# A change to a kernel

A Trainium2 kernel in raw Bass. Each change is traced through the code before it is run; then its result is given, and at the end why.

## The inputs

From the reference program:

~~~python
kernel_name = 'mk_flamingo_gated_d4_seqx_r4_42fd64'
~~~

The reference program's inputs, by name, type and shape:

~~~text
x: float32 [2, 1024, 256]
ctx_768: float32 [2, 77, 192]
mask_BxS2_bk0: bool [2, 77]
g_xattn: float32 [4]
g_ffn: float32 [4]
L0_xattn_ln1_g: float32 [256]
L0_xattn_ln1_b: float32 [256]
L0_xattn_ln2_g: float32 [192]
L0_xattn_ln2_b: float32 [192]
L0_xattn_Wq: float32 [256, 256]
L0_xattn_bq: float32 [256]
L0_xattn_Wk: float32 [192, 256]
L0_xattn_bk: float32 [256]
L0_xattn_Wv: float32 [192, 256]
L0_xattn_bv: float32 [256]
L0_xattn_Wo: float32 [256, 256]
L0_xattn_bo: float32 [256]
L0_ffn_gate_w: float32 [8, 256]
L0_ffn_gate_bias: float32 [8]
L0_ffn_Wu: float32 [8, 1024, 256]
L0_ffn_bu: float32 [8, 1024]
L0_ffn_Wd: float32 [8, 256, 1024]
L0_ffn_bd: float32 [8, 256]
L0_ffn_sWu: float32 [1024, 256]
L0_ffn_sbu: float32 [1024]
L0_ffn_sWd: float32 [256, 1024]
L0_ffn_sbd: float32 [256]
L1_xattn_ln_x_g: float32 [192]
L1_xattn_ln_x_b: float32 [192]
L1_xattn_ln_l_g: float32 [256]
L1_xattn_ln_l_b: float32 [256]
L1_xattn_qn_g: float32 [64]
L1_xattn_kn_g: float32 [64]
L1_xattn_Wq: float32 [256, 256]
L1_xattn_Wkv: float32 [512, 192]
L1_xattn_Wlkv: float32 [512, 256]
L1_xattn_Wo: float32 [256, 256]
L1_xattn_bo: float32 [256]
L1_ffn_gate_w: float32 [8, 256]
L1_ffn_gate_b: float32 [8]
L1_ffn_expert_w: float32 [8, 256, 256]
L1_ffn_expert_b: float32 [8, 256]
L2_xattn_Wq: float32 [256, 256]
L2_xattn_bq: float32 [256]
L2_xattn_Wk: float32 [192, 256]
L2_xattn_bk: float32 [256]
L2_xattn_Wv: float32 [192, 256]
L2_xattn_bv: float32 [256]
L2_xattn_Wo: float32 [256, 256]
L2_xattn_bo: float32 [256]
L2_xattn_ln_gamma: float32 [256]
L2_xattn_ln_beta: float32 [256]
L2_ffn_Wg: float32 [256, 1024]
L2_ffn_bg: float32 [1024]
L2_ffn_Wu: float32 [256, 1024]
L2_ffn_bu: float32 [1024]
L2_ffn_Wd: float32 [1024, 256]
L2_ffn_bd: float32 [256]
L2_ffn_Wq: float32 [256, 512]
L2_ffn_keys: float32 [4, 64, 2, 64]
L2_ffn_down_embed: float32 [1024, 256]
L2_ffn_up_embed: float32 [1024, 256]
L3_xattn_Wq: float32 [256, 512]
L3_xattn_Wk: float32 [192, 512]
L3_xattn_Wv: float32 [192, 512]
L3_xattn_Wo: float32 [512, 256]
L3_xattn_bo: float32 [256]
L3_ffn_W1: float32 [8, 256, 1024]
L3_ffn_b1: float32 [8, 1024]
L3_ffn_W2: float32 [8, 1024, 256]
L3_ffn_b2: float32 [8, 256]
L3_ffn_Wr: float32 [256, 8]
L3_ffn_br: float32 [8]
~~~

## The kernel

This version passes the check below. Parts that the changes do not touch are left out, as marked.

~~~python
import concourse.bass as bass
from concourse import mybir
from concourse.alu_op_type import AluOpType as ALU
from contextlib import ExitStack
F32 = mybir.dt.float32
F32R = mybir.dt.float32r
U32 = mybir.dt.uint32
U8 = mybir.dt.uint8
ACT = mybir.ActivationFunctionType
X_AXIS = mybir.AxisListType.X
P = 128
B, S, D = 2, 1024, 256
KC, DC = 77, 192
TILES = B * S // P
TPB = S // P
CT = 4
CHUNKS = TILES // CT
CPB = CHUNKS // B
CTOK = CT * P
KD = D // P
EXPERTS = 8
SBUF_BYTES = 212800
BANK = 512
FLT_MAX = 3.4028234663852886e38
LN_EPS = 1e-5
WB = 1024
HALF = 512
MLP_PARTS = 4
L0_HALVES = (EXPERTS + 1) * 2
L3_HALVES = EXPERTS * 2
BLOCKS = (["a0", "a1", "a1k"] + [f"f1_{i}" for i in range(4)] + ["a2"]
          + [f"m2u_{i}" for i in range(MLP_PARTS)] + ["m2d_0", "m2d_1", "pq", "pd_0", "pd_1", "a3q", "a3o"]
          + [f"f{k}{way}_{i}" for k, n in ((0, L0_HALVES), (3, L3_HALVES)) for i in range(n) for way in "ud"])
COLS = {}
# ... lines 35 to 40 left out
NCOLS = _n
ROWS = ["bo0", "bo1", "bd2", "bo3", "gamma2", "beta2", "bq2", "bo2"]
GATED_ROWS = {"bo0": 0, "bo1": 1, "bd2": 6, "bo3": 3, "gamma2": 2, "beta2": 2}
class Hold:
    def __init__(self, it, free):
        self.it, self.free, self.done, self.over = it, free, None, False
    def until(self, *counts):
        assert not self.over, "a buffer is used after it was handed on"
        self.done = list(counts)
class Ring:
    def __init__(self, buffers):
        self.held, self.turn = [Hold(b, []) for b in buffers], 0
        for h in self.held:
            h.done = []
    def take(self):
        i = self.turn % len(self.held)
        was = self.held[i]
        assert was.done is not None, f"{was.it} is handed on before its holder has said when it is done"
        was.over = True
        self.held[i] = Hold(was.it, was.done)
        self.turn += 1
        return self.held[i]
class Job:
    def __init__(self, kind, phases, tile=0, c=0, b=0, layer=0, key=0, item=0, h=0, name="", gain=None, second=False,
                 big=False, whole=False, final=False, plain=False):
        self.kind, self.phases, self.tile, self.c, self.b, self.layer, self.key = kind, phases, tile, c, b, layer, key
        self.item, self.h, self.name, self.gain, self.second = item, h, name, gain, second
        self.big, self.whole, self.final, self.plain = big, whole, final, plain
class Signals:
    def __init__(self, semaphore):
        self.semaphore, self.sems, self.counts = semaphore, {}, {}
    def raised(self, name, by=1):
        if name not in self.counts or self.counts[name] >= 2000:
            n = sum(k[0] == name for k in self.sems)
            self.sems[name, n] = self.semaphore(f"{name}_{n}")
            self.sems[name, -1] = self.sems[name, n]
            self.counts[name] = 0
        self.counts[name] += by
        return (self.sems[name, -1], self.counts[name])
class Steps:
    def __init__(self, signals, name):
        self.signals, self.name, self.at = signals, name, None
    def next(self):
        self.at = self.signals.raised(self.name)
        return (self.at[0], 1)
def along(ap, axis, n):
    u = ap.unsqueeze(axis)
    shape = list(u.shape)
    shape[axis] = n
    return u.to_broadcast(shape)
def tiles_of(c):
    return range(c * CT, (c + 1) * CT)
def chunks_of(b):
    return range(b * CPB, (b + 1) * CPB)
def timeline():
    slots = {}
    def put(slot, rank, job, phase):
        slots.setdefault(slot, []).append((rank, len(slots.get(slot, [])), job, phase))
    def small(job, at, offsets=None):
        for p in range(job.phases):
            put(at + (offsets[p] if offsets else p), 1, job, p)
        return at + (offsets[-1] if offsets else job.phases - 1) + 1
    def weights(name, at, hi_at, whole=False):
        job = Job("weight", 3, name=name, whole=whole)
        return small(job, at, [0, max(0, hi_at - at), max(0, hi_at - at)])
    def expert(layer, b, e, at, pace=1.0):
        n = EXPERTS + (1 if layer == 0 else 0)
        plain = (layer, b) in ((0, 1), (3, 0))
        def slot(step):
            return at + int(step * pace + 4) - 4
# ... lines 111 to 125 left out
    def experts(layer, b, at, first, last, pace=1.0):
        for e in range(first, last):
            expert(layer, b, e, at + int((e - first) * 16 * pace), pace)
        return at + int((last - first) * 16 * pace)
    def tokens(key, c, at, gain=None, second=False, offsets=None):
        return small(Job("tokens", 4 if second else 3, key=key, c=c, gain=gain, second=second), at, offsets)
    def attend(layer, b, at, pace, aside=False):
        n = {0: 7, 3: 7}[layer]
        ready, end = None, at
        for i, c in enumerate(chunks_of(b)):
            for k, t in enumerate(tiles_of(c)):
                done = small(Job("attention", n, layer=layer, tile=t, b=b), at + int((i * CT + k) * pace))
            s = tokens(2 * layer + 1, c, max(done, end - 2), offsets=[0, 2, 5] if aside else None)
            ready = s if ready is None else ready
            end = small(Job("router", 4, layer=layer, key=2 * layer + 1, c=c), s + (1 if aside else 0),
                        [0, 1, 4, 6] if aside else [0, 1, 3, 5])
        return ready, end
# ... lines 143 to 259 left out
def build_program(nc, A):
    ctx = ExitStack()
    with ctx:
        place = [(nc.sbuf_usable_end - SBUF_BYTES + 63) // 64 * 64]
        def sb(name, shape, dt=F32, over=None):
            size = 4
            for k in shape[1:]:
                size *= k
            off = place[0] if over is None else over
            if over is None:
                place[0] += (size + 31) // 32 * 32
                assert place[0] <= nc.sbuf_usable_end, f"no room for {name}"
            return nc.alloc_sbuf_tensor_at(name, shape, dt, offset=off)
        def sem(name):
            return ctx.enter_context(nc.semaphore(name))
        signals = Signals(sem)
        raised = signals.raised
        X = sb("X", [P, TILES, D])
        XTh = sb("XT_hi", [P, KD, B * S], F32R)
        XTl = sb("XT_lo", [P, KD, B * S], F32R)
        def split_buffer(name, n):
            at = place[0]
            hi, lo = sb(f"{name}_hi", [P, n], F32R), sb(f"{name}_lo", [P, n], F32R)
            return hi, lo, sb(f"{name}_raw", [P, n], F32, at + 4 * n), at
        def h_buffer(name):
            hi, lo, raw, at = split_buffer(name, CTOK)
            return hi, lo, raw, sb(f"{name}_whole", [P, 2 * CTOK], F32, at)
        def weight_slot(name):
            hi, lo, raw, at = split_buffer(name, WB)
            return hi, lo, raw, sb(f"{name}_whole", [P, 2 * WB], F32, at), f"{name}_load"
# ... lines 290 to 302 left out
        ONES = sb("ONES", [P, 1024], F32, keys1_at)
        MASK = sb("MASK", [P, 1024], F32, keys1_at + 4096)
        SIM = sb("SIM", [P, 8, 64], F32, keys1_at + 8192)
        GRID = sb("GRID", [P, 2, 256], F32, keys1_at + 10240)
        EXB = sb("EXB", [P, 64 + 256 + 32], F32, keys1_at + 12288)
        RY = sb("RY", [P, 4, 64], F32, keys1_at + 13696)
# ... lines 309 to 322 left out
        KEYS = sb("KEYS", [P, 4, P], F32, keys1_at + 16384)
# ... lines 324 to 339 left out
        RW = sb("RW", [P, CHUNKS, CT, EXPERTS + 1])
# ... lines 341 to 349 left out
        CA = sb("CA", [P, 4, 8])
        CX = sb("CX", [P, 4, 16])
        pz = sb("pz", [P, 16])
        wide = [ctx.enter_context(nc.psum_tensor(f"wide{i}", [P, 2 * BANK], F32)) for i in range(2)]
        banks = ([w[:, i * BANK:(i + 1) * BANK] for w in wide for i in range(2)]
                 + [ctx.enter_context(nc.psum_tensor(f"bank{i}", [P, BANK], F32)) for i in range(4, 8)])
        up_ring, small_banks, ops_ring = Ring(banks[0:2]), Ring(banks[4:7]), Ring(banks[7:8])
# ... lines 357 to 359 left out
        def col(name, i=0, n=P):
            return cols[0:n, COLS[name][0] + i:COLS[name][0] + i + 1]
        def row(name):
            return rows[:, ROWS.index(name), :]
        HEADS = {0: 1, 2: 16, 3: 8}
        EDIM = {0: 256, 2: 256, 3: 512}
        GATE = {0: 0, 1: 1, 3: 2}
# ... lines 367 to 374 left out
        W, at = {}, {"keys1_region": [], "keys23": [], "scratch": [], "router": [], "ones": [], "summing": None}
# ... lines 376 to 426 left out
        def plan_context1(j, p):
            if p == 0:
                j.w = p_ring.take()
                for _ in range(2):
                    j.loaded = raised("ctxw1_load", 16)
            else:
                plan_key_tail(j, p - 1)
                if p == 1:
                    j.w.until(j.kv_done)
# ... lines 436 to 452 left out
        def plan_keys1(j, p):
            plan_key_tail(j, p)
            if p == 0:
                c = j.tile // CT
                j.xt, j.w = xt_at[c], W["a1k"]
                xt_free[c] = [j.kv_done]
                j.w.hold.until(j.kv_done)
# ... lines 460 to 503 left out
        def plan_weight(j, p):
            if p == 0:
                j.hold = (big_ring if j.big else small_ring).take()
                j.loaded = raised(j.hold.it[4], 16)
                W[j.name] = j
            elif not j.whole and not j.plain:
                if p == 1:
                    j.hi = raised("weight_hi")
                else:
                    j.lo = raised("weight_lo")
# ... lines 514 to 548 left out
        def plan_out(j, n_e, w, p, first):
            if p == 0:
                j.ot, j.ot_hi, j.ot_lo = ot_ring.take(), raised("out_hi"), raised("out_lo")
                j.ops.until(j.ot_hi, j.ot_lo)
            else:
                j.po, j.projected = small_banks.take(), raised("out_projected")
                j.ot.until(j.projected)
                w.hold.until(j.projected)
                if j.layer != 2:
                    j.x_added = raised("x_added")
                    j.po.until(j.x_added)
                    x_at[j.tile] = j.x_added
        def plan_row(j):
            j.x_old, j.x_seen = x_at[j.tile], x_seen[j.tile]
            j.row_added = raised("row_added")
        def plan_attention(j, p):
            if j.layer == 0:
                plan_attention0(j, p)
            else:
                plan_attention3(j, p)
        def plan_query(j, c):
            j.xt = xt_at[c]
            j.ps, j.q_done = small_banks.take(), raised("q_done")
            xt_free[c] = [j.q_done]
            j.w.hold.until(j.q_done)
        def plan_attention0(j, p):
# ... lines 575 to 596 left out
            elif p == 5:
                j.ops, j.summed = ops_ring.take(), raised("values_done")
                j.pT.until(j.summed)
                at["keys23"] = [j.summed]
# ... lines 601 to 603 left out
        def plan_cosine(j, p):
# ... lines 605 to 608 left out
                if i == 0:
                    at["q2"] = h_ring.take()
                j.chunk_q = at["q2"]
                j.q = j.chunk_q.it[3][:, i * D:(i + 1) * D]
                j.sq, j.tn, j.q_at = qs_ring.take(), tn_ring.take(), raised("q_biased")
                j.ps.until(j.q_at)
                j.squared, j.pow = raised("q_squared"), raised("norm_pow")
                j.sq.until(j.squared)
            elif p == 1:
                j.ps2, j.turned, j.qT, j.qT_at = small_banks.take(), raised("q_turned"), qT_ring.take(), raised("qT_copied")
                j.ps2.until(j.qT_at)
                j.scale = raised("q_scale")
            elif p == 2:
                j.up = [up_ring.take() for _ in range(2)]
                j.wide_free = [j.up[0].free + j.up[1].free, acc_free[0] + acc_free[1]]
                j.pb, j.scored, j.exp = p_ring.take(), [raised("scored") for _ in range(2)], [raised("score_exp") for _ in range(2)]
                j.qT.until(j.scored[1])
                for u in j.up:
                    u.until(j.exp[0])
                for k in range(2):
                    acc_free[k] = [j.exp[1]]
                j.tn.until(j.exp[1])
                j.q_row = raised("row_added")
            elif p in (3, 4):
                if p == 3:
                    j.pT, j.ps4, j.p_turned, j.pT_at = big_ring.take(), [], [], []
                for k in range(2):
                    j.ps4.append(small_banks.take())
                    j.p_turned.append(raised("p_turned"))
                    j.pT_at.append(raised("pT_copied") if k == 0 else raised("pT_moved"))
                    j.ps4[-1].until(j.pT_at[-1])
                if p == 4:
                    j.pb.until(j.p_turned[3])
            elif p == 5:
                j.ops, j.pv, j.on, j.on_at = ops_ring.take(), raised("values_done"), qs_ring.take(), raised("out_normal")
                j.pT.until(j.pv)
                j.ops.until(j.on_at)
                at["keys23"] = [j.pv]
                j.ot, j.ot_hi = ot_ring.take(), raised("out_hi")
            elif p == 6:
                j.ot_lo = raised("out_lo")
                j.on.until(j.ot_lo)
            elif p == 7:
                j.po, j.projected, j.z_at = small_banks.take(), raised("out_projected"), raised("z_added")
                j.ot.until(j.projected)
                j.w.hold.until(j.projected)
                j.po.until(j.z_at)
            elif p == 8:
                j.ln, j.eps, j.pow2 = ln_ring.take(), raised("z_eps"), raised("rstd_pow")
            else:
                j.z_gamma = raised("z_gamma")
                j.z_beta = raised("z_beta")
                j.ln.until(j.z_gamma)
                j.x_old, j.x_seen = x_at[j.tile], x_seen[j.tile]
                j.x_added = raised("x_pool_added")
                x_at[j.tile] = j.x_added
                if i == CT - 1:
                    j.chunk_q.until(j.x_added)
        def plan_attention3(j, p):
            if p == 0:
                j.w, j.wo, j.kv = W["a3q"], W["a3o"], at["kv3"]
                plan_query(j, j.tile // CT)
                j.qs, j.q_at = qs_ring.take(), raised("q_copied")
                j.ps.until(j.q_at)
            elif p == 1:
                j.ps2, j.turned, j.qT, j.qT_at = small_banks.take(), raised("q_turned"), qT_ring.take(), raised("qT_copied")
                j.qs.until(j.turned)
                j.ps2.until(j.qT_at)
            elif p == 2:
                j.tn, j.pb = tn_ring.take(), p_ring.take()
                j.ps3, j.scored, j.shifted = [], [], []
                for g in range(2):
                    j.ps3.append(small_banks.take())
# ... lines 682 to 699 left out
            elif p == 5:
                j.ops, j.pv = ops_ring.take(), [raised("values_done") for _ in range(2)]
                for g in range(2):
                    j.pT[g].until(j.pv[g])
                at["keys23"] = [j.pv[1]]
                plan_out(j, 4, j.wo, 0, 2)
            else:
# ... lines 707 to 728 left out
        def plan_pair1(j, p):
# ... lines 730 to 771 left out
            else:
                if j.h == 0:
                    j.q.ops = ops_ring.take()
                j.pv = raised("values_done")
                for i in range(2):
                    j.pT[i].until(j.pv)
                j.q.pv = j.pv
                j.q.scaled = raised("out_scaled")
                j.rs.until(j.q.scaled)
                j.scaled = j.q.scaled
                at["keys23"] = [j.scaled]
        def plan_out1(j, p):
            if p == 0:
                j.layer, j.w = 1, W["a1"]
                j.q = at["q1", j.tile]
                j.ops = j.q.ops
                plan_row(j)
                at["keys1_region"] = [j.q.pv]
            plan_out(j, 2, j.w, p, 2)
        def plan_router(j, p):
# ... lines 792 to 917 left out
        def plan_keys(j, p):
            j.old = at["scratch"] + at["keys1_region"]
            j.loaded = raised("keys_load", 16)
            at["keys"] = j.loaded
# ... lines 922 to 987 left out
        def plan_store(j, p):
            j.x_added = x_at[j.c * CT + p]
            at["stored"] = raised("out_store", 16)
        PLAN = {"load": plan_load, "context": plan_context, "context0": plan_context0, "context1": plan_context1,
# ... lines 992 to 997 left out
        def product(e, out, lhs, rhs, first, last):
            (lh, ll), (rh, rl) = lhs, rhs
            e.matmul(out, lh, rh, start=first, stop=False, skip_group_check=True)
            e.matmul(out, lh, rl, start=False, stop=False, skip_group_check=True)
            return e.matmul(out, ll, rh, start=False, stop=last, skip_group_check=True)
        def xt(k, lo, hi):
            return (XTh[:, k, lo:hi], XTl[:, k, lo:hi])
        def wv(job, lo, hi):
            return (job.hold.it[0][:, lo:hi], job.hold.it[1][:, lo:hi])
        def tensor(e):
            def turn(out, in_):
                n = in_.shape[0]
                return e.transpose(out, in_, ident[0:n, 0:n])
            def wait_weights(job):
                e.wait_ge(*job.hi)
                e.wait_ge(*job.lo)
            def wait_xt(j):
                e.wait_ge(*j.xt[0])
                e.wait_ge(*j.xt[1])
            def wait_free(hold):
                for t in hold.free:
                    e.wait_ge(*t)
            def query(j, n):
                t0 = j.tile * P
                wait_xt(j)
                wait_weights(j.w)
                wait_free(j.ps)
                for k in range(KD):
                    m = product(e, j.ps.it[:, 0:n], xt(k, t0, t0 + P), wv(j.w, k * n, (k + 1) * n), k == 0, k == KD - 1)
                m.then_inc(j.q_done[0], 1)
            def turn_query(j, src, ready, n):
                e.wait_ge(*ready)
                wait_free(j.ps2)
                for i in range(n):
                    m = turn(j.ps2.it[:, i * P:(i + 1) * P], src.it[:, i * P:(i + 1) * P])
                m.then_inc(j.turned[0], 1)
            def project_out(j, w, w0, n):
                e.wait_ge(*j.ot_hi)
                e.wait_ge(*j.ot_lo)
                wait_weights(w)
                wait_free(j.po)
                hi, lo = j.ot.it
                for i in range(n):
                    m = product(e, j.po.it[:, 0:D], (hi[:, i * P:(i + 1) * P], lo[:, i * P:(i + 1) * P]),
                                wv(w, w0 + i * D, w0 + (i + 1) * D), i == 0, i == n - 1)
                m.then_inc(j.projected[0], 1)
            def turn_keys(j, parts):
                e.wait_ge(*j.normal)
                wait_free(j.ps2)
                for i in range(2):
                    m = turn(j.ps2.it[:, i * P:i * P + parts], j.kn_words[0:parts, i * P:(i + 1) * P])
                m.then_inc(j.turned[0], 1)
            for j, p in order:
# ... lines 1051 to 1069 left out
                elif kind == "context0":
# ... lines 1071 to 1080 left out
                    elif p == 2:
                        w3 = j.w.it[:, 0:1024].rearrange("p (k n) -> p k n", k=2)
                        for i in range(2):
                            wait_free(j.pv[i])
                            for k, n in ((0, P), (1, DC - P)):
                                m = e.matmul(j.pv[i].it[0:KC, 0:D], ctxT[1][0:n, k, i * KC:(i + 1) * KC],
                                             w3[0:n, k, D:2 * D], start=k == 0, stop=k == 1)
                            m.then_inc(j.v_done[i][0], 1)
# ... lines 1089 to 1151 left out
                elif kind == "attention":
# ... lines 1153 to 1157 left out
                    elif layer == 0:
# ... lines 1159 to 1172 left out
                        elif p == 5:
                            e.wait_ge(*j.pT_at)
                            wait_free(j.ops)
                            for i in range(2):
                                m = e.matmul(j.ops.it[:, i * P:(i + 1) * P], V0[:, j.tile // TPB, i * P:(i + 1) * P],
                                             j.pT.it[0:KC, 0:P], start=True, stop=True)
                            m.then_inc(j.summed[0], 1)
                        elif p == 6:
                            project_out(j, j.w, KD * 256, 2)
                    else:
                        if p == 2:
# ... lines 1184 to 1186 left out
                            for g in range(2):
                                wait_free(j.ps3[g])
                                for i in (2 * g, 2 * g + 1):
                                    m = e.matmul(j.ps3[g].it[:, 2 * (i % 2) * KC:2 * (i % 2 + 1) * KC],
                                                 j.qT.it[:, i * P:(i + 1) * P],
                                                 KT3[:, i, :, :].rearrange("p h k -> p (h k)"), start=True, stop=True)
                                m.then_inc(j.scored[g][0], 1)
                        elif p == 4:
# ... lines 1195 to 1201 left out
                        elif p == 5:
                            wait_free(j.ops)
                            for g in range(2):
                                e.wait_ge(*j.pT_at[g])
                                for h in range(4):
                                    hh = 4 * g + h
                                    m = e.matmul(j.ops.it[64 * (hh % 2):64 * (hh % 2) + 64, (hh // 2) * P:(hh // 2 + 1) * P],
                                                 V3[:, hh * 64:(hh + 1) * 64], j.pT[g].it[0:KC, h * P:(h + 1) * P],
                                                 start=True, stop=True)
                                m.then_inc(j.pv[g][0], 1)
                        elif p == 6:
                            project_out(j, j.wo, 0, 4)
                elif kind == "cosine":
                    if p == 0:
                        query(j, D)
                    elif p == 1:
                        e.wait_ge(*j.q_at)
                        wait_free(j.ps2)
                        for i in range(2):
                            m = turn(j.ps2.it[:, i * P:(i + 1) * P], j.q[:, i * P:(i + 1) * P])
                        m.then_inc(j.turned[0], 1)
                    elif p == 2:
                        e.wait_ge(*j.qT_at)
                        for t in j.kv:
                            e.wait_ge(*t)
                        for i in range(2):
                            for t in j.wide_free[i]:
                                e.wait_ge(*t)
                            for r in range(2):
                                m = e.matmul(wide[i][:, r * BANK:r * BANK + 4 * KC], j.qT.it[64 * r:64 * r + 64, i * P:(i + 1) * P],
                                             KT2[64 * r:64 * r + 64, i, :, :].rearrange("p h k -> p (h k)"), start=True, stop=True)
                            m.then_inc(j.scored[i][0], 1)
                    elif p in (3, 4):
                        if p == 3:
                            e.wait_ge(*j.exp[1])
                        for g in (2 * p - 6, 2 * p - 5):
                            wait_free(j.ps4[g])
                            for h in range(4):
                                m = turn(j.ps4[g].it[0:KC, h * P:(h + 1) * P], j.pb.it[:, (4 * g + h) * KC:(4 * g + h + 1) * KC])
                            m.then_inc(j.p_turned[g][0], 1)
                    elif p == 5:
                        for t in j.pT_at:
                            e.wait_ge(*t)
                        e.wait_ge(*at["load"].ones2)
                        wait_free(j.ops)
                        pT = j.pT.it[3]
                        for i in range(2):
                            for values in (True, False):
                                for two in range(2):
                                    for q4 in range(4):
                                        hh = 8 * i + 2 * q4 + two
                                        c0 = i * P if values else D + i * P
                                        m = e.matmul(j.ops.it[32 * q4:32 * q4 + 32, c0:c0 + P],
                                                     V2[:, hh // 2, two, :] if values else ones2[:, two, :],
                                                     pT[0:KC, hh * P:(hh + 1) * P], start=two == 0, stop=two == 1)
                        m.then_inc(j.pv[0], 1)
                    elif p == 7:
                        project_out(j, j.w, KD * 256, 2)
                elif kind == "query1":
                    if p == 0:
                        query(j, D)
                    elif p == 2:
                        turn_query(j, j.qn, j.normal, 2)
                    elif p == 3:
                        e.wait_ge(*j.qT_at)
                        e.wait_ge(*j.k1)
                        wait_free(j.ps3)
                        for h in (0, 2, 1, 3):
                            r = 64 * (h % 2)
                            if h == 1:
                                e.wait_ge(*j.halfway)
                            m = e.matmul(j.ps3.it[:, h * KC:(h + 1) * KC], j.qT.it[r:r + 64, (h // 2) * P:(h // 2 + 1) * P],
                                         KT1[r:r + 64, h // 2, S:S + KC], start=True, stop=True)
                            if h == 2:
                                m.then_inc(j.halfway[0], 1)
                        m.then_inc(j.scored[0], 1)
                elif kind == "pair1":
                    c = j.h
                    if p == 0:
                        e.wait_ge(*j.q.qT_at)
                        e.wait_ge(*j.k1)
                        for r in range(2):
                            for t in j.wide_free[r]:
                                e.wait_ge(*t)
                        for n in range(2):
                            for r in range(2):
                                m = e.matmul(wide[r][:, n * BANK:(n + 1) * BANK], j.q.qT.it[64 * r:64 * r + 64, c * P:(c + 1) * P],
                                             KT1[64 * r:64 * r + 64, c, n * 512:(n + 1) * 512], start=True, stop=True)
                                if n == 1:
                                    m.then_inc(j.scored[r][0], 1)
                    elif p == 2:
                        for r in range(2):
# ... lines 1294 to 1311 left out
                    elif p == 4:
                        if c == 0:
                            wait_free(j.q.ops)
                        for i in (0, 1, 2):
                            e.wait_ge(*j.pT_at[i])
                        for blk in (TPB,) + tuple(range(TPB)):
# ... lines 1318 to 1321 left out
                            for r in range(2):
                                src = j.pT[0].it[0:KC, r * P:(r + 1) * P] if blk == TPB else j.pT_words[r][:, blk * P:(blk + 1) * P]
                                m = e.matmul(j.q.ops.it[64 * r:64 * r + 64, c * P:(c + 1) * P],
                                             V1[0:kp, blk, (2 * c + r) * 64:(2 * c + r + 1) * 64], src, start=blk == TPB and c == 0,
                                             stop=blk == TPB - 1, skip_group_check=True)
                        m.then_inc(j.pv[0], 1)
                elif kind == "out1":
                    if p == 1:
                        project_out(j, j.w, 512, 2)
                elif kind == "router":
# ... lines 1332 to 1348 left out
                    elif p == 3:
                        e.wait_ge(*j.rwT_at)
                        for i in range(2):
                            wait_free(j.ps3[i])
                            for t in range(2):
                                q = 2 * i + t
                                m = e.matmul(j.ps3[i].it[:, t * D:(t + 1) * D], j.rwT.it[r0:r0 + ne, q * P:(q + 1) * P],
                                             bdown[r0:r0 + ne, :], start=True, stop=True)
                            m.then_inc(j.biased[i][0], 1)
                elif kind == "expert":
# ... lines 1359 to 1370 left out
                    elif p > 15:
# ... lines 1372 to 1382 left out
                        for i in range(CT):
# ... lines 1384 to 1387 left out
                            if j.plain:
                                m = e.matmul(out, raw[:, i * P:(i + 1) * P], j.wd[f // 4].hold.it[2][:, f % 4 * D:(f % 4 + 1) * D],
                                             start=f == 0 and i % 2 == 0, stop=f == 7, skip_group_check=True)
                            else:
                                m = product(e, out, (hh[:, i * P:(i + 1) * P], hl[:, i * P:(i + 1) * P]),
# ... lines 1393 to 1435 left out
                elif kind == "peer":
# ... lines 1437 to 1441 left out
                    elif p == 2:
# ... lines 1443 to 1445 left out
                        for i in range(4):
                            m = e.matmul(j.ps3.it[:, i * P:(i + 1) * P], j.qT.it[:, i * P:(i + 1) * P], KEYS[:, i, :],
                                         start=True, stop=True)
                        m.then_inc(j.scored[0], 1)
                    elif p == 14:
# ... lines 1451 to 1473 left out
        def scalar(e):
            steps = Steps(signals, "scalar_step")
            def wait_free(hold):
                for t in hold.free:
                    e.wait_ge(*t)
            def key_values(j, parts, slot):
                e.wait_ge(*j.kv_done)
                for t in j.region:
                    e.wait_ge(*t)
                e.activation(V1[0:parts, slot, :], j.ps.it[0:parts, D:2 * D], ACT.Copy).then_inc(j.v_at[0], 1)
                wait_free(j.kn)
                e.activation(j.kn_words[0:parts, 0:D], j.ps.it[0:parts, 0:D], ACT.Copy).then_inc(j.raw[0], 1)
                e.activation(j.kn_words[0:parts, D:2 * D], j.ps.it[0:parts, 0:D], ACT.Square).then_inc(j.squared[0], 1)
            def key_columns(j, parts, key0):
                e.wait_ge(*j.turned)
                e.activation(KT1[:, :, key0:key0 + parts],
                             j.ps2.it[:, 0:2 * P].rearrange("p (e k) -> p e k", e=2)[:, :, 0:parts], ACT.Copy,
                             scale=col("kng")).then_inc(j.kt_at[0], 1)
            def out_high(j, n):
                wait_free(j.ot)
                e.activation(j.ot.it[0][:, 0:n * P], j.ops.it[:, 0:n * P], ACT.Copy).then_inc(j.ot_hi[0], 1)
            for j, p in order:
                kind, b = j.kind, j.b
# ... lines 1497 to 1566 left out
                elif kind == "attention":
# ... lines 1568 to 1585 left out
                    else:
# ... lines 1587 to 1601 left out
                        elif p == 5:
                            e.wait_ge(*j.pv[1])
                            out_high(j, 4)
                elif kind == "cosine":
# ... lines 1606 to 1628 left out
                    elif p == 5:
                        e.wait_ge(*j.on_at)
                        wait_free(j.ot)
                        e.activation(j.ot.it[0][:, 0:2 * P], j.on.it[:, 0:2 * P], ACT.Copy).then_inc(j.ot_hi[0], 1)
                elif kind == "query1":
                    if p == 0:
# ... lines 1635 to 1727 left out
        def vector(e):
            steps = Steps(signals, "vector_step")
            def wait_free(hold):
                for t in hold.free:
                    e.wait_ge(*t)
            def statistics(src, ln, n, parts, eps):
                st6, mv, rs = ln
                for i in range(n):
                    e.bn_stats(st6[0:parts, i, :], src(i)).then_inc(*steps.next())
                e.wait_ge(*steps.at)
                for i in range(n):
                    e.bn_aggr(mv[0:parts, i, :], st6[0:parts, i, :]).then_inc(*steps.next())
                e.wait_ge(*steps.at)
                e.tensor_scalar(rs[0:parts, 0:n], mv[0:parts, 0:n, 1], LN_EPS, None, ALU.add).then_inc(eps[0], 1)
            def normalise(src, dst, ln, n, parts, normal):
                st6, mv, rs = ln
                for i in range(n):
                    m = e.tensor_scalar(dst(i), src(i), mv[0:parts, i, 0:1], rs[0:parts, i:i + 1], ALU.subtract, ALU.mult)
                m.then_inc(normal[0], 1)
            def head_norms(j, sq, parts, tn):
                e.wait_ge(*j.pow)
                e.wait_ge(*j.raw)
                q3 = sq[0:parts, 0:D].rearrange("p (h d) -> p h d", d=64)
                e.tensor_tensor(q3, q3,
                                along(tn[0:parts, 0:4], 2, 64), ALU.mult).then_inc(j.normal[0], 1)
            def head_sums(j, sq, parts, tn):
                e.wait_ge(*j.squared)
                wait_free(j.tn)
                e.tensor_reduce(tn[0:parts, 4:8], sq[0:parts, D:2 * D].rearrange("p (h d) -> p h d", d=64), X_AXIS,
                                ALU.add).then_inc(*steps.next())
                e.wait_ge(*steps.at)
                e.tensor_scalar(tn[0:parts, 0:4], tn[0:parts, 4:8], 1 / 64, 1e-16, ALU.mult, ALU.max).then_inc(j.summed[0], 1)
            def inverse_norm(j, tn, parts, factor):
                e.wait_ge(*j.pow)
                e.tensor_scalar(tn[0:parts, 0:1], tn[0:parts, 0:1], 1e-12, None, ALU.max).then_inc(*steps.next())
                e.wait_ge(*steps.at)
                return e.reciprocal(tn[0:parts, 1:2], tn[0:parts, 0:1])
            def out_low(j, n):
                e.wait_ge(*j.ot_hi)
                hi, lo = j.ot.it
                e.tensor_tensor(lo[:, 0:n * P], j.ops.it[:, 0:n * P], hi[:, 0:n * P].bitcast(F32),
                                ALU.subtract).then_inc(j.ot_lo[0], 1)
            def residual(j, layer):
                e.wait_ge(*j.projected)
                e.wait_ge(*j.row_added)
                e.scalar_tensor_tensor(X[:, j.tile, :], j.po.it[:, 0:D], tg[:, layer:layer + 1], X[:, j.tile, :],
                                       ALU.mult, ALU.add).then_inc(j.x_added[0], 1)
            def normal_p(j, pb, n, sums):
                tn = j.tn.it
                e.wait_ge(*j.exp[-1] if n == 16 else j.exp)
                p3 = pb[:, 0:n * KC].rearrange("p (h k) -> p h k", k=KC)
                e.tensor_reduce(tn[:, 0:n], p3, X_AXIS, ALU.add).then_inc(*steps.next())
                e.wait_ge(*steps.at)
                e.reciprocal(tn[:, 28:28 + n], tn[:, 0:n]).then_inc(*steps.next())
                e.wait_ge(*steps.at)
                e.tensor_tensor(p3, p3, along(tn[:, 28:28 + n], 2, KC), ALU.mult).then_inc(j.normal[0], 1)
            for j, p in order:
# ... lines 1785 to 1809 left out
                elif kind == "context0":
                    if p == 2:
                        e.wait_ge(*j.row)
                        for i in range(2):
                            e.wait_ge(*j.v_done[i])
                            e.tensor_tensor(V0[:, i, :], j.pv[i].it[0:KC, 0:D], j.r.it[0:KC, 0:D],
                                            ALU.add).then_inc(j.v_at[i][0], 1)
                elif kind in ("context1", "keys1"):
# ... lines 1818 to 1881 left out
                elif kind == "attention":
                    layer = j.layer
                    if layer == 0:
# ... lines 1885 to 1891 left out
                        elif p == 2:
                            e.wait_ge(*j.scored)
                            wait_free(j.tn)
                            e.tensor_reduce(j.tn.it[:, 20:21], j.ps3.it[:, 0:KC], X_AXIS, ALU.max,
                                            negate=True).then_inc(j.top[0], 1)
                        elif p == 3:
                            tn = j.tn.it
                            e.wait_ge(*j.exp)
                            e.reciprocal(tn[:, 28:29], tn[:, 0:1]).then_inc(*steps.next())
                            e.wait_ge(*steps.at)
                            e.tensor_scalar(j.pb.it[:, 0:KC], j.pb.it[:, 0:KC], tn[:, 28:29], None,
# ... lines 1903 to 1907 left out
                    else:
                        if p == 2:
# ... lines 1910 to 1912 left out
                            for g in range(2):
                                e.wait_ge(*j.scored[g])
                                pv = j.ps3[g].it[:, 0:4 * KC].rearrange("p (h k) -> p h k", k=KC)
                                top = tn[:, 20 + 4 * g:24 + 4 * g]
                                e.tensor_reduce(top, pv, X_AXIS, ALU.max).then_inc(*steps.next())
                                e.wait_ge(*steps.at)
                                e.tensor_tensor(j.pb.it[:, g * 4 * KC:(g + 1) * 4 * KC].rearrange("p (h k) -> p h k", k=KC), pv,
                                                along(top, 2, KC), ALU.subtract).then_inc(j.shifted[g][0], 1)
                        elif p == 3:
                            normal_p(j, j.pb.it, 8, None)
                        elif p == 4:
                            e.wait_ge(*j.p_turned[1])
                            wait_free(j.pT[1])
                            e.tensor_copy(j.pT[1].it[0:KC, :], j.ps4[1].it[0:KC, :]).then_inc(j.pT_at[1][0], 1)
                        elif p == 5:
                            out_low(j, 4)
                        elif p == 6:
                            residual(j, 3)
                elif kind == "cosine":
                    tn = j.tn.it
                    if p == 0:
                        e.wait_ge(*j.q_done)
                        wait_free(j.chunk_q)
                        e.tensor_tensor(j.q, j.ps.it[:, 0:D], row("bq2"), ALU.add).then_inc(j.q_at[0], 1)
                    elif p == 1:
                        e.wait_ge(*j.pow)
                        e.tensor_scalar(tn[:, 16:17], tn[:, 16:17], 1e-12, None, ALU.max).then_inc(*steps.next())
                        e.wait_ge(*steps.at)
                        e.reciprocal(tn[:, 18:19], tn[:, 16:17]).then_inc(*steps.next())
                        e.wait_ge(*steps.at)
                        e.tensor_scalar(tn[:, 17:18], tn[:, 18:19], 0.25, None, ALU.mult).then_inc(j.scale[0], 1)
                    elif p in (3, 4):
                        g = 2 * p - 5
                        e.wait_ge(*j.p_turned[g])
                        if p == 3:
                            wait_free(j.pT)
                        e.tensor_copy(j.pT.it[3][0:KC, g * 512:(g + 1) * 512], j.ps4[g].it[0:KC, :]).then_inc(j.pT_at[g][0], 1)
                    elif p == 5:
                        e.wait_ge(*j.pv)
                        wait_free(j.on)
                        e.reciprocal(j.on.it[:, D:2 * D], j.ops.it[:, D:2 * D]).then_inc(*steps.next())
                        e.wait_ge(*steps.at)
                        e.tensor_tensor(j.on.it[:, 0:D], j.ops.it[:, 0:D], j.on.it[:, D:2 * D], ALU.mult).then_inc(j.on_at[0], 1)
                    elif p == 6:
                        e.wait_ge(*j.ot_hi)
                        hi, lo = j.ot.it
                        e.tensor_tensor(lo[:, 0:D], j.on.it[:, 0:D], hi[:, 0:D].bitcast(F32), ALU.subtract).then_inc(j.ot_lo[0], 1)
                    elif p == 7:
                        e.wait_ge(*j.projected)
                        e.wait_ge(*j.q_row)
                        e.tensor_tensor(j.q, j.po.it[:, 0:D], j.q, ALU.add).then_inc(j.z_at[0], 1)
                    elif p == 8:
                        e.wait_ge(*j.z_at)
                        wait_free(j.ln)
                        statistics(lambda i: j.q, j.ln.it, 1, P, j.eps)
                    elif p == 9:
                        e.wait_ge(*j.pow2)
                        n = steps.next()
                        normalise(lambda i: j.q, lambda i: j.q, j.ln.it, 1, P, n)
                        e.wait_ge(*steps.at)
                        e.tensor_tensor(j.q, j.q, row("gamma2"), ALU.mult).then_inc(j.z_gamma[0], 1)
                elif kind == "query1":
                    if p == 0:
                        head_sums(j, j.qn.it, P, j.tn.it)
                    elif p == 1:
                        head_norms(j, j.qn.it, P, j.tn.it)
                    elif p == 2:
                        e.wait_ge(*j.turned)
                        wait_free(j.qT)
                        e.tensor_scalar(j.qT.it[:, 0:2 * P], j.ps2.it[:, 0:2 * P], col("qng"), 0.125, ALU.mult,
                                        ALU.mult).then_inc(j.qT_at[0], 1)
                    else:
                        bb = j.tile // TPB
                        s3 = j.sc.it[:, :].rearrange("p (h k) -> p h k", k=KC)
                        e.wait_ge(*j.scored)
                        wait_free(j.sc)
                        e.tensor_tensor(s3, j.ps3.it[:, 0:4 * KC].rearrange("p (h k) -> p h k", k=KC),
                                        along(maskf[:, bb, :], 1, 4), ALU.mult).then_inc(j.masked[0], 1)
                        e.wait_ge(*j.masked)
                        e.tensor_tensor(s3, s3, along(maskn[:, bb, :], 1, 4), ALU.add).then_inc(j.sc_at[0], 1)
                elif kind == "pair1":
                    tn = j.tn.it
                    if p == 0:
                        wait_free(j.tn)
                        e.wait_ge(*j.q.sc_at)
                        for r in range(2):
# ... lines 1999 to 2002 left out
                            e.wait_ge(*steps.at)
                            e.tensor_reduce(tn[:, o + 3:o + 4], tn[:, o:o + 2], X_AXIS, ALU.max, negate=True).then_inc(j.top[r][0], 1)
                    elif p == 1:
                        t2 = tn[:, 0:16].rearrange("p (r k) -> p r k", k=8)
# ... lines 2007 to 2009 left out
                        e.wait_ge(*steps.at)
                        e.reciprocal(t2[:, :, 7], t2[:, :, 6]).then_inc(*steps.next())
                        wait_free(j.rs)
                        for t in j.region:
# ... lines 2014 to 2023 left out
                    else:
                        out = j.q.ops.it[:, j.h * P:(j.h + 1) * P]
                        e.wait_ge(*j.pv)
                        e.wait_ge(*j.rsT_at)
                        e.tensor_tensor(out, out, j.rs.it[:, P:2 * P], ALU.mult).then_inc(j.scaled[0], 1)
# ... lines 2029 to 2033 left out
                elif kind == "router":
                    lf = [sm[:, i, :] for i in range(8)]
                    L = [f.rearrange("p (t e) -> p t e", e=8) for f in lf]
                    gate, ne = tg[:, 4 + j.layer:5 + j.layer], EXPERTS
                    def top_two(src):
                        for i in range(CT):
                            m = e.max(L[2][:, i, :], src[:, i, :])
                        m.then_inc(*steps.next())
                        e.wait_ge(*steps.at)
                    def over_sum():
                        e.wait_ge(*steps.at)
                        e.reciprocal(lf[4][:, 8:8 + CT], lf[4][:, 0:CT]).then_inc(*steps.next())
                        e.wait_ge(*steps.at)
                        e.tensor_tensor(L[1], L[1], along(lf[4][:, 8:8 + CT], 2, ne), ALU.mult).then_inc(*steps.next())
                        e.wait_ge(*steps.at)
# ... lines 2049 to 2146 left out
                elif kind == "peer":
# ... lines 2148 to 2214 left out
                    elif p == 9:
# ... lines 2216 to 2219 left out
                        e.wait_ge(*steps.at)
                        e.reciprocal(pz[:, 4:8], pz[:, 0:4]).then_inc(*steps.next())
                        t8 = T8[:, :, :].rearrange("p h a -> p (h a)")
                        e.tensor_reduce(t8, GRID[:, 0, :].rearrange("p (h b) -> p h b", b=8), X_AXIS, ALU.add)
# ... lines 2224 to 2266 left out
            def wait_free(hold):
                for t in hold.free:
                    e.wait_ge(*t)
            def root(rs, power, done):
                e.tensor_tensor(rs, rs, power, ALU.pow).then_inc(done[0], 1)
            def add_row(j, layer):
                e.wait_ge(*j.x_old)
                e.wait_ge(*j.x_seen)
                e.tensor_tensor(X[:, j.tile, :], X[:, j.tile, :], row(f"bo{layer}"), ALU.add).then_inc(j.row_added[0], 1)
# ... lines 2276 to 2350 left out
            def wait_free(hold):
                for t in hold.free:
                    e.wait_ge(*t)
            def load_halves(w, name, token):
                w3 = w.it[:, 0:1024].rearrange("p (k n) -> p k n", k=2)
                wait_free(w)
                e.dma_start(w3[:, 0, :], A[name][0:P, :]).then_inc(token[0], 16)
                e.dma_start(w3[0:DC - P, 1, :], A[name][P:DC, :]).then_inc(token[0], 16)
# ... lines 2359 to 2413 left out
def lay_out(np, inputs):
    def kmajor(w):
        k, n = w.shape
        return np.ascontiguousarray(w.reshape(k // P, P, n).transpose(1, 0, 2).reshape(P, -1))
    def block(*parts):
        out = np.zeros((P, WB), np.float32)
        at = 0
        for p in parts:
            out[:, at:at + p.shape[1]] = p
            at += p.shape[1]
        return out
# ... lines 2425 to 2453 left out
    def put(name, v):
        v = np.asarray(v, np.float32).reshape(-1)
        at, n = COLS[name]
        full = np.zeros(n * P, np.float32)
        full[:v.size] = v
        cols[:, at:at + n] = full.reshape(n, P).T
# ... lines 2460 to 2479 left out
    return {
# ... lines 2481 to 2484 left out
        "iota": np.tile(np.arange(64, dtype=np.float32), (P, 1)),
        "rank8": np.tile(np.arange(8, dtype=np.float32) - 100, (P, 1)),
# ... lines 2487 to 2496 left out
def kernel(**inputs):
# ... lines 2498 to 2503 left out
    for name, a in laid.items():
        a = np.ascontiguousarray(a)
        arrays["in_" + name] = a
        A[name] = nc.dram_tensor("in_" + name, a.shape, mybir.dt.from_np(a.dtype), kind="ExternalInput").ap()
    A["out"] = nc.dram_tensor("out_0", (B, S, D), F32, kind="ExternalOutput").ap()
# ... lines 2509 to 2512 left out
~~~

## The check

Each version is built for the chip and then run in the instruction-level simulator with its race detector on. The run must end, and the outputs must be finite and agree with the reference within bounds. A version can fail by a data race, a semaphore race, a deadlock, NaN or inf, wrong values, a read of memory that it has not written, or a refusal by the build. The simulator fills memory that was never written with NaN and refuses most reads of bytes that still belong to an earlier tile. The race detector takes semaphore waits and drains, with what follows from them, as order. Queue order serves between TensorE's matmuls and transposes, except in the row-tile case below; on another engine it does not order a compute instruction's write after an earlier compute instruction's read, whatever the distance. It also counts as data races, when nothing orders them, two engines on one PSUM bank and 32-partition quadrant, reads included; two matmuls from different row tiles of one tiling mode into one bank and quadrant; and two Pool instructions in which different Q7 cores both read or both write the same 16 partitions, the cores being counted from each operand's start partition. A wait on an engine's compute instruction covers its earlier compute instructions. Most reads of SBUF or PSUM bytes last written under another tensor's name are refused, padding included.

## Change 1, to the kernel above

~~~diff
--- before.py
+++ after.py
@@ -642,6 +642,7 @@
             elif p == 5:
                 j.ops, j.pv, j.on, j.on_at = ops_ring.take(), raised("values_done"), qs_ring.take(), raised("out_normal")
                 j.pT.until(j.pv)
+                j.sums_done = raised("sums_done")
                 j.ops.until(j.on_at)
                 at["keys23"] = [j.pv]
                 j.ot, j.ot_hi = ot_ring.take(), raised("out_hi")
@@ -1245,8 +1246,8 @@
                         e.wait_ge(*at["load"].ones2)
                         wait_free(j.ops)
                         pT = j.pT.it[3]
-                        for i in range(2):
-                            for values in (True, False):
+                        for values in (False, True):
+                            for i in range(2):
                                 for two in range(2):
                                     for q4 in range(4):
                                         hh = 8 * i + 2 * q4 + two
@@ -1254,7 +1255,7 @@
                                         m = e.matmul(j.ops.it[32 * q4:32 * q4 + 32, c0:c0 + P],
                                                      V2[:, hh // 2, two, :] if values else ones2[:, two, :],
                                                      pT[0:KC, hh * P:(hh + 1) * P], start=two == 0, stop=two == 1)
-                        m.then_inc(j.pv[0], 1)
+                            m.then_inc((j.pv if values else j.sums_done)[0], 1)
                     elif p == 7:
                         project_out(j, j.w, KD * 256, 2)
                 elif kind == "query1":
@@ -1948,9 +1949,10 @@
                             wait_free(j.pT)
                         e.tensor_copy(j.pT.it[3][0:KC, g * 512:(g + 1) * 512], j.ps4[g].it[0:KC, :]).then_inc(j.pT_at[g][0], 1)
                     elif p == 5:
-                        e.wait_ge(*j.pv)
+                        e.wait_ge(*j.sums_done)
                         wait_free(j.on)
                         e.reciprocal(j.on.it[:, D:2 * D], j.ops.it[:, D:2 * D]).then_inc(*steps.next())
+                        e.wait_ge(*j.pv)
                         e.wait_ge(*steps.at)
                         e.tensor_tensor(j.on.it[:, 0:D], j.ops.it[:, 0:D], j.on.it[:, D:2 * D], ALU.mult).then_inc(j.on_at[0], 1)
                     elif p == 6:
~~~

### Trace

1. Hunks in order.
 - Plan, cosine `p == 5`: adds `j.sums_done = raised("sums_done")`, a new semaphore name counted by 1 per tile.
 - Tensor, cosine `p == 5`: the `values` loop becomes the outer one, with `False` first. The outputs are `j.ops.it[32*q4:32*q4+32, c0:c0+P]`.
 - Tensor, same phase: `m.then_inc` moves into the `values` loop and picks `j.sums_done` or `j.pv`.
 - Vector, cosine `p == 5`: the reciprocal waits on `j.sums_done`, and the wait on `j.pv` moves between the reciprocal and the multiply.

2. Which memory `j.ops` is. `ops_ring` is `Ring(banks[7:8])`, so it has one buffer, the tensor `bank7` of shape `[P, BANK]` fp32. That is 512 x 4 = 2048 bytes, one PSUM bank. With D = 256 the values occupy columns 0:256 and the sums 256:512, so both halves lie in one physical bank, on all four quadrants.

3. Tensor loop by hand.
 - First pass, `values` False, i=0, two=0, q4=0: hh=0, c0=256, output partitions 0:32, columns 256:384, start=True.
 - q4=3, two=1: hh=7, partitions 96:128, stop=True.
 - i=1, q4=0, two=0: hh=8, columns 384:512.
 - The last of the 16 sums matmuls is hh=15, partitions 96:128, and it increments `sums_done`.
 - The next 16 have `values` True: the first has hh=0, c0=0, partitions 0:32, columns 0:128; the last has hh=15, columns 128:256, and it increments `pv`.

4. Does the new order break accumulation? Each group is two=0 with start, then two=1 without, on one quadrant q4 and one column block. Between them run only matmuls for the other three quadrants. The Trainium skill's PSUM page says a first matmul clears the written bits of the bank in its own quadrants only, and clears no data. So the values groups leave the finished sums intact, and each two=1 finds its bit set. The arithmetic is unchanged.

5. Do the increments balance? Per tile `sums_done` is raised once in the plan and once by Tensor, as `then_inc` sits inside the `values` loop but outside `for i`. `pv` is likewise raised once. Neither wait depends on a later Vector result: Tensor's phase 5 waits only for `pT_at`, `ones2` and `wait_free(j.ops)` before all 32 matmuls. No cycle appears. Matmuls complete in program order, so an increment on the last sums matmul covers the other 15.

6. Is the data of the reciprocal ready? It reads `j.ops.it[:, D:2 * D]` after `sums_done`, which covers every sums write. Its destination `j.on.it[:, D:2 * D]` is guarded by `wait_free(j.on)`. The multiply then waits on `pv` and `steps.at`, so it sees both the values and the reciprocal. No byte is read stale.

7. Can the reciprocal run while Tensor still writes that bank? Tensor has no wait between the 16th and 17th matmul; the only statement there is the increment. Vector issues `e.reciprocal(j.on.it[:, D:2 * D], j.ops.it[:, D:2 * D])` once `sums_done` is reached. The 16 values matmuls into `j.ops.it[32 * q4:32 * q4 + 32, 0:256]` follow the increment. `e.wait_ge(*j.pv)`, which ordered them before any Vector read, now stands after the reciprocal.

8. Does any other wait order the pair? Before the reciprocal Vector has `sums_done` and `wait_free(j.on)`. The latter holds completions of earlier users of the `qs_ring` buffer, which cannot cover this tile's values matmuls, since this tile's `on_at` comes only later. In the other direction, Tensor would have to wait for the reciprocal's step increment, and it does not. The pair is unordered both ways.

9. Do disjoint columns excuse it? The check counts two engines on one bank and quadrant as a race, reads included. The Trainium skill's PSUM page says the same of the chip: TensorE write with VectorE read on one bank and quadrant collides even at disjoint columns. The reciprocal spans 128 partitions, so all four quadrants meet. The first cosine tile already has it, as does each later one.

10. Remaining places. `j.ops.until(j.on_at)` still frees the bank after the multiply, which follows `pv`; `j.pT.until(j.pv)` still covers both passes, since values come last. Part of `plan_cosine` and of the kernel-wide semaphore count is left out; one extra semaphore is small, and the total cannot be formed from the printed lines.

11. Weighing. Values, signals and buffer release hold. The reciprocal's read of `bank7` against the 16 values matmuls is unordered on every schedule, from the first cosine tile on. The forecast is a data race in the form of a PSUM bank conflict.

Verdict before the run: it fails with a data race (chance of passing: 3 in 100).

### Result

The version failed with a data race.

~~~text
PsumBankConflict: PSUM bank conflict (core 0): DVE READ(bank7) and the earlier PE WRITE(bank7) both use PSUM bank 7, partitions 0-31, and nothing orders them: the earlier instruction is PE instruction #4377 and engine DVE is only synchronized with PE instructions through #4364.
Prior Instruction I-6741 :  PE Matmult out=[dt.float32@bank7_set+128:[[512, 32], [1, 128]]] in=[dt.float32@W2_whole_63_set+1152:[[2048, 77], [1, 128]], dt.float32@V2_127_set+288:[[512, 77], [1, 32]]] start_tensor_calc=False stop_tensor_calc=True tile_size=(128, 32) tile_position=(0, 0) 
Current Instruction I-27294 : DVE Reciprocal wait:S[q_squared_0]>=10 out=[dt.float32@QS1_104_set+256:[[512, 128], [1, 256]]] in=[dt.float32@bank7_set+256:[[512, 128], [1, 256]]]  update:S[vector_step_0]++1
Prior Instruction Traceback:
  File 
~~~

## Trying a fix

Step 7 found it. PE #4377 is the thirteenth values matmul (hh = 9, columns 128:256); DVE is synchronized through #4364, the last sums matmul. The sums need a bank other than `bank7`, since a Tensor wait for the reciprocal would remove the intended overlap.

~~~diff
--- before.py
+++ after.py
@@ -643,5 +643,6 @@
                 j.ops, j.pv, j.on, j.on_at = ops_ring.take(), raised("values_done"), qs_ring.take(), raised("out_normal")
                 j.pT.until(j.pv)
-                j.sums_done = raised("sums_done")
+                j.sums_bank, j.sums_done = small_banks.take(), raised("sums_done")
+                j.sums_bank.until(j.on_at)
                 j.ops.until(j.on_at)
                 at["keys23"] = [j.pv]
@@ -1246,4 +1247,5 @@
                         e.wait_ge(*at["load"].ones2)
                         wait_free(j.ops)
+                        wait_free(j.sums_bank)
                         pT = j.pT.it[3]
                         for values in (False, True):
@@ -1252,6 +1254,6 @@
                                     for q4 in range(4):
                                         hh = 8 * i + 2 * q4 + two
-                                        c0 = i * P if values else D + i * P
-                                        m = e.matmul(j.ops.it[32 * q4:32 * q4 + 32, c0:c0 + P],
+                                        out = (j.ops if values else j.sums_bank).it
+                                        m = e.matmul(out[32 * q4:32 * q4 + 32, i * P:(i + 1) * P],
                                                      V2[:, hh // 2, two, :] if values else ones2[:, two, :],
                                                      pT[0:KC, hh * P:(hh + 1) * P], start=two == 0, stop=two == 1)
@@ -1952,5 +1954,5 @@
                         e.wait_ge(*j.sums_done)
                         wait_free(j.on)
-                        e.reciprocal(j.on.it[:, D:2 * D], j.ops.it[:, D:2 * D]).then_inc(*steps.next())
+                        e.reciprocal(j.on.it[:, D:2 * D], j.sums_bank.it[:, 0:D]).then_inc(*steps.next())
                         e.wait_ge(*j.pv)
                         e.wait_ge(*steps.at)
~~~

The reciprocal reads a bank of `small_banks` while the values matmuls write `bank7`, so the pair no longer meets. `on_at` follows the reciprocal on Vector and frees the new bank. The risk is the extra take in a ring of three: a left-out holder that spans phases could trip the assertion in `take` or close a wait cycle. The printed holders name their release in the phase that takes them, so a pass is likely. Chance of passing: 86 in 100.

The patched version passed the check.

The run confirms that the sums fit in a bank from `small_banks`, with no race or deadlock, though the patched version was not run on a chip. The patch cures the fault and keeps the overlap. It gives up a little freedom: `on_at` holds the bank past the reciprocal. The forecast's claim about printed holders goes too far: for `j.ps3.append(small_banks.take())` the release is not printed.

## Why change 1 failed

The rule is in the check and the Trainium skill's PSUM page: with nothing to order them, a TensorE write and a VectorE read on one bank and quadrant can collide even at disjoint columns. Before the change, `e.wait_ge(*j.pv)` stood before the reciprocal, and `pv` followed all 32 matmuls. On a chip, accesses that overlap in time can end the run with status 1004 and give the reciprocal wrong data (not run).

The trace in hindsight. The forecast was right. Steps 7 to 9 decided it, and they hold: no wait between the sums and values matmuls, `e.wait_ge(*j.pv)` after the reciprocal, and disjoint columns no excuse. The accumulation order of step 4 and the release of buffers in step 10 were not tested by the failing run, which stopped at the conflict. The patched version keeps the same matmul order and passes, but with the sums in a bank of their own, so it does not test both halves in one bank. Step 10 noted left-out lines, but the finding did not rest on them.

To carry over. When a wait is split so that Vector reads part of a PSUM tensor early, check whether TensorE's remaining matmuls write the same bank and quadrants; disjoint columns do not separate them, but a different bank, different quadrants or a wait does. The same holds for any two engines on one bank and quadrant, reads against reads included.
